# A change to a kernel

A Trainium2 kernel in raw Bass. Each change is traced through the code before it is run; then its result is given, and at the end why.

## The inputs

The reference program's inputs, by name, type and shape:

~~~text
x: float32 [6250, 64]
src: int32 [206250]
dst: int32 [206250]
edge_attr_4: float32 [206250, 4]
L0_gnn_WM: float32 [4, 128, 64]
L0_gnn_bM: float32 [4, 64]
L0_gnn_WU: float32 [4, 1216, 64]
L0_gnn_bU: float32 [4, 64]
L0_gnn_gamma_t: float32 [4, 64]
L0_gnn_beta_t: float32 [4, 64]
L0_gnn_Wmix: float32 [4, 64, 64]
L0_gnn_bmix: float32 [4, 64]
L0_gnn_gamma_o: float32 [4, 64]
L0_gnn_beta_o: float32 [4, 64]
~~~

## The kernel

This version passes the check below. Parts that the changes do not touch are left out, as marked.

~~~python
import math
from contextlib import ExitStack
import concourse.bass as bass
from concourse import mybir
F32, I32, BF16 = mybir.dt.float32, mybir.dt.int32, mybir.dt.bfloat16
ALU = mybir.AluOpType
ACT = mybir.ActivationFunctionType
AX = mybir.AxisListType
ds = bass.ds
P = 128
N = 6250
E = 206250
D = 64
LAYERS = 4
AGGS = 6
DELTA = 2.5
EPS = 1e-5
TILES = -(-N // P)
TT = TILES + 1
HALF = TT // 2
DUMMY = TILES
LAST = N - (TILES - 1) * P
FC = HALF * P
VALID = ((HALF - 1) * P + LAST, (HALF - 1) * P)
BLOCK = 550
BLOCKS = E // BLOCK
SEARCHES = TILES + 1
ROUND = 64
WIN_STEP, WIN = 16, ROUND + 16
WINDOWS = E // WIN_STEP + 1
WIN_DIRECT = (E - WIN) // WIN_STEP + 1
TAIL0 = WIN_DIRECT * WIN_STEP
TAIL_REAL = E - TAIL0
TAIL = (WINDOWS - WIN_DIRECT - 1) * WIN_STEP + WIN
GROUP, SLOTS = 7, 3
BODY = GROUP * SLOTS
ITERS = -(-(ROUND + -(-E // P)) // BODY)
COLS = ITERS * BODY
FLATC = COLS + ROUND
COUNTING = max(ROUND + 2, ITERS)
BIG_TILES = -(-(E // (ROUND + 1)) // P)
BIG_GROUP = 4
BINS = ROUND + 2
BT = BINS * TILES
SCAN_CHUNKS = 7
SCAN = BT // SCAN_CHUNKS
PAY = D + 4
HUGE = 3.0e38
WIDE = 4 * P
FULL = VALID[1] // WIDE
A_AB, A_U, A_U0, A_MIX, A_BM, A_COL = 0, 128, 704, 768, 832, 896
A_ALL = A_COL + 6
NU = 3 * AGGS // 2
W_AB, W_U0, W_MIX, W_BM, W_COL, W_U = 0, 256, 384, 512, 576, 582
W_ALL = W_U + (2 * NU + 1) * D
C_BMIX, C_GT, C_BT, C_GO, C_BO, C_BU = (W_COL + i for i in range(6))
PAIRS = [(5, 0), (1, 2), (4, 3)]
def build(nc, x, src, dst, WM, bM, WU, bU, gamma_t, beta_t, Wmix, bmix, gamma_o, beta_o, out):
    assert E == BLOCKS * BLOCK and BLOCKS <= 512
    assert BT == SCAN * SCAN_CHUNKS and SCAN <= 512 and VALID[1] == FULL * WIDE
    windows = nc.dram_tensor("windows", (WINDOWS, WIN), I32).ap()
    pos_d = nc.dram_tensor("pos_d", (TILES * P, PAY), F32).ap()
    table = nc.dram_tensor("table", (TILES * P, 2 * D), F32).ap()
    with ExitStack() as ctx:
        def sb(name, shape, dt=F32):
            return ctx.enter_context(nc.sbuf_tensor(name, shape, dt))
        def sem(name):
            return ctx.enter_context(nc.semaphore(name))
# ... lines 69 to 73 left out
        tiny = sb("tiny", [P, 1])
        epsc = sb("epsc", [P, 1])
        weights = sb("weights", [P, LAYERS + 1, A_ALL])
        W = sb("W", [P, W_ALL])
        flat = sb("flat", [P, 3, FLATC], I32)
        colo = sb("colo", [1, TT], I32)
        nid = sb("nid", [P, TILES], I32)
        rank_i = sb("rank_i", [P, TILES], I32)
        scal = sb("scal", [P, 8, TT])
        DEG, RDEN, HAS, AMP, ATT, TMP0, TMP1, LEN = (scal[:, k, :] for k in range(8))
        XP = sb("XP", [P, TILES, PAY])
        acc = sb("acc", [P, 2, TT, 2 * D])
        SS, MM = acc[:, 0, :, :], acc[:, 1, :, :]
        MS = sb("MS", [P, TT, 2 * D])
        B = sb("B", [P, TT, D])
        hT = sb("hT", [P, FC])
        HU = sb("HU", [P, TT, D])
        HUT = sb("HUT", [P, FC])
# ... lines 92 to 94 left out
        SM = sb("SM", [P, 2 * D])
        QM = sb("QM", [P, 2 * D])
        XB = sb("XB", [P, 3 * D])
        MMH = sb("MMH", [P, 2 * D])
        VS = sb("VS", [P, 2 * D])
        negid = sb("negid", [P, P])
        ident = D3[:, 0:P]
        WS = sb("WS", [P, P])
        sums_u = sb("sums_u", [P, HALF])
        sums_o = sb("sums_o", [P, FULL + 1])
        col = sb("col", [P, 16])
        Z = MS[:, :, :].rearrange("p t f -> p (t f)")[:, 0:FC]
        OT = MS[:, :, :].rearrange("p t f -> p (t f)")[:, FC:2 * FC]
        AGT = MS[:, 0:9, :].rearrange("p (c s) n -> p c (s n)", c=3)
        JUNK = HU[:, :, :].rearrange("p t f -> p (t f)")
        bank = [ctx.enter_context(nc.psum_tensor(f"bank{i}", [P, 512], F32)) for i in range(8)]
# ... lines 111 to 116 left out
        LT = sb("LT", [64, 1])
        LT2 = sb("LT2", [P, 1])
        used = [0]
        def small(n, dt=F32, rows=P):
            used[0] += n
            assert used[0] <= FC
            v = HUT[0:rows, used[0] - n:used[0]]
            return v if dt == F32 else v.bitcast(dt)
        nd = small(SEARCHES)
        ndi = small(SEARCHES, I32)
        c1 = small(SEARCHES)
        c2 = small(SEARCHES)
        blki = small(SEARCHES, I32)
        rp = small(SEARCHES)
        key = small(TILES)
        binsi = small(COUNTING, I32)
        start_i = small(TILES, I32)
        win_i = small(TILES, I32)
        offb = small(4 * TILES, I32).rearrange("p (k t) -> p k t", k=4)
        body_k = small(COUNTING)
        tail_i = small(TAIL, I32, rows=1)
        flatHU = HU[:, :, :].rearrange("p t f -> p (t f)")
# ... lines 139 to 147 left out
        flatMS = MS[:, :, :].rearrange("p t f -> p (t f)")
# ... lines 149 to 152 left out
        shrug = B[:, :, :].rearrange("p t f -> p (t f)")[:, 0:10 * BLOCK // 2].bitcast(BF16).rearrange("p (s b) -> p s b", b=BLOCK)
        onehot = flatMS[:, 4096:4096 + BT // 2].bitcast(BF16)
        before = flatMS[:, 0:BT]
        pack = acc[:, :, :, :].rearrange("p a t f -> p (a t f)")[:, 0:TT * 3 * ROUND].bitcast(I32).rearrange("p (t w) -> p t w", w=3 * ROUND)
        past = HU[:, 0:TILES, :].bitcast(I32)
        pay = XP
        names = ("passed big_reset big_mx big_mx2 big_ready big_found big_rows kb_done big_v big_next big_added ld_x ld_w ld_smp smp_done smp_ps c1_done win_st tail_ld "
                 "pool_c dve_c c2_done hot_done ps1 ps1_used ps2 rank_done pos_ld win_ld lenT lt_done colps colo_done "
                 "packed flat_done turns_done its_c sc_pos xp_act h0_done h0_ps h0_ev v a "
                 "w_now w_rest a_ps b_ps b_done tab_ready tab_sc idx_ready added cls "
                 "tile_in v_ps var_done vs_done turned agt hu_ps hut_done mean_done sq_done var_sum fold_ps "
                 "aff1 ws_done zb_done leaky mix_ps z_done ot_done aff2 r_done h_next root fin_ps fin_ev fin_sc").split()
        S = {n: sem(n) for n in names}
        gat = [sem(f"gathered{i}") for i in range(SLOTS)]
        blk_s = [sem(f"block_found{i}") for i in range(7)]
        def wait(eng, s, value):
            eng.wait_ge(S[s] if isinstance(s, str) else s, value)
            if not isinstance(value, int):
                eng.sem_inc(S["passed"])
        def chained(eng, name):
            n = [0]
            def step(ins):
                n[0] += 1
                ins.then_inc(S[name], 1)
                eng.wait_ge(S[name], n[0])
            return step
# ... lines 179 to 181 left out
        BIG_STEPS = 17
        STEPS_ALL = 8
        h3 = hT[:, :].rearrange("p (j n) -> p j n", n=P)
# ... lines 185 to 189 left out
        steps = [slice(m * WIDE, min((m + 1) * WIDE, FC)) for m in range(FULL + 1)]
        def load_offsets(dve, c0):
            _, values = nc.values_load_multi_w_load_instructions(
                flat[0:1, 2, ds(c0, GROUP)], engines=[mybir.EngineType.DVE], min_val=0, max_val=DUMMY * 2 * D,
                skip_runtime_bounds_check_because="flat holds tile numbers up to DUMMY, times 2 * D")
            return values
        @block.sync
        def _(sp):
            with nc.allow_non_contiguous_dma(reason="one sample of each block"):
                sp.dma_start(samples_i[0:1, :], bass.AP(dst.tensor, 0, [[E, 1], [BLOCK, BLOCKS]])).then_inc(S["ld_smp"], 16)
            sp.wait_ge(S["dve_c"], 1)
            full = N // TILES
            sp.dma_start(pay[0:full, :, 0:D], x[0:full * TILES, :].rearrange("(p i) f -> p i f", i=TILES)).then_inc(S["ld_x"], 16)
            rest = N - full * TILES
            sp.dma_start(pay[full:full + 1, 0:rest, 0:D], x[full * TILES:N, :].rearrange("(p i) f -> p i f", p=1)).then_inc(S["ld_x"], 16)
            even = WIN_DIRECT // 16 * 16
            sp.dma_start(windows[0:even, :], bass.AP(src.tensor, 0, [[WIN_STEP, even], [1, WIN]])).then_inc(S["win_st"], 16)
            sp.dma_start(windows[even:WIN_DIRECT, :],
                         bass.AP(src.tensor, even * WIN_STEP, [[WIN_STEP, WIN_DIRECT - even], [1, WIN]])).then_inc(S["win_st"], 16)
            sp.dma_start(tail_i[0:1, 0:TAIL_REAL], src[TAIL0:E].rearrange("(p f) -> p f", p=1)).then_inc(S["tail_ld"], 16)
            sp.wait_ge(S["tail_ld"], 16)
            for i in range(WINDOWS - WIN_DIRECT):
                sp.dma_start(windows[WIN_DIRECT + i:WIN_DIRECT + i + 1, :],
                             tail_i[0:1, i * WIN_STEP:i * WIN_STEP + WIN]).then_inc(S["win_st"], 16)
            sp.wait_ge(S["sc_pos"], 16 * TILES)
            sp.dma_start(XP[:, :, :], pos_d.rearrange("(t p) f -> p t f", p=P)).then_inc(S["pos_ld"], 16)
            sp.wait_ge(S["fin_sc"], 16 * TILES)
        @block.scalar
        def _(act):
            act.wait_ge(S["dve_c"], 1)
            for h in range(2):
                r = slice(64 * h, 64 * h + 64)
                w = weights[r, 0:LAYERS, :]
                act.dma_start(w[:, :, A_AB:A_AB + 64], WM[:, 0:64, :].rearrange("l k n -> k l n")).then_inc(S["ld_w"], 16)
                act.dma_start(w[:, :, A_AB + 64:A_AB + 128], WM[:, 64:128, :].rearrange("l k n -> k l n")).then_inc(S["ld_w"], 16)
                act.dma_start(w[:, :, A_U0:A_U0 + 64], WU[:, 0:64, :].rearrange("l k n -> k l n")).then_inc(S["ld_w"], 16)
                act.dma_start(w[:, :, A_MIX:A_MIX + 64], Wmix.rearrange("l k n -> k l n")).then_inc(S["ld_w"], 16)
                for c, pair in enumerate(PAIRS):
                    for s in range(3):
                        k0 = 64 + s * AGGS * D + pair[h] * D
                        o = A_U + c * 192 + s * 64
                        act.dma_start(w[:, :, o:o + 64], WU[:, k0:k0 + D, :].rearrange("l k n -> k l n")).then_inc(S["ld_w"], 16)
                with nc.allow_non_contiguous_dma(reason="one value per partition"):
                    for o, v in ((C_BMIX, bmix), (C_GT, gamma_t), (C_BT, beta_t), (C_GO, gamma_o), (C_BO, beta_o), (C_BU, bU)):
                        act.dma_start(w[:, :, A_COL - W_COL + o:A_COL - W_COL + o + 1], v.rearrange("l (k n) -> k l n", n=1)).then_inc(S["ld_w"], 16)
            act.dma_start(weights[:, 0:LAYERS, A_BM:A_BM + D], bass.AP(bM.tensor, 0, [[0, P], [D, LAYERS], [1, D]])).then_inc(S["ld_w"], 16)
            act.wait_ge(S["win_ld"], 1)
            nc.scalar.activation(TMP1, DEG, ACT.Ln, bias=onesf[:, 0:1]).then_inc(S["a"], 1)
            act.wait_ge(S["h0_done"], 1)
            nc.scalar.activation(c1[:, 0:TILES], c2[:, 0:TILES], ACT.Sqrt, bias=epsc[:, :], scale=1.0 / D).then_inc(S["a"], 1)
            for j in range(HALF):
                act.wait_ge(S["h0_ps"], j + 1)
                ins = nc.scalar.copy(hT[:, j * P:(j + 1) * P], bank[2 + j % 2][:, 0:P]).then_inc(S["h0_ev"], 1)
                if j % 4 == 3 or j == HALF - 1:
                    act.wait_ge(S["h0_ev"], j + 1)
                    act.sem_inc(S["h_next"])
            act.wait_ge(S["turns_done"], 1)
            with act.Fori(0, TT) as t:
                o = act.value_load(colo[0:1, ds(t, 1)], min_val=0, max_val=COLS)
                wait(act, "packed", t + 1)
                wait(act, "flat_done", t + 1)
                nc.scalar.copy(flat[:, :, ds(o, ROUND)],
                               pack[:, ds(t, 1), :].rearrange("p t (k j) -> p (t k) j", k=3)).then_inc(S["flat_done"], 1)
            its = act.value_load(turns[0:1, 0:1], min_val=1, max_val=ITERS)
            with act.Fori(0, LAYERS) as l:
                for m in range(FULL + 1):
                    t0, n = 8 * m, min(8, TT - 8 * m)
                    wait(act, "a_ps", l * (FULL + 1) + m + 1)
                    a3 = bank[5 + m % 2][:, 0:n * D].rearrange("p (t f) -> p t f", f=D)
                    nc.scalar.copy(MS[:, t0:t0 + n, 0:D], a3)
                    nc.scalar.activation(MS[:, t0:t0 + n, D:2 * D], a3, ACT.Square).then_inc(S["tab_ready"], 1)
                def tile(t):
                    k = l * TILES + t
                    at = ds(t, 1)
                    flat2 = lambda v: v[:, at, :].rearrange("p t f -> p (t f)")
                    end = act.value_load(colo[0:1, ds(t + 1, 1)], min_val=0, max_val=COLS)
                    wait(act, "added", l * its * BODY + end + 1)
                    s, q, b = sums[:, ds(t * (2 * D), D)], sums[:, ds(t * (2 * D) + D, D)], flat2(B)
                    nc.scalar.mul(QM[:, 0:D], q, RDEN[:, at])
                    nc.scalar.activation(QM[:, D:2 * D], s, ACT.Square, scale=RDEN[:, at])
                    nc.scalar.mul(XB[:, 0:D], b, DEG[:, at])
                    nc.scalar.mul(XB[:, D:2 * D], b, HAS[:, at])
                    nc.scalar.mul(XB[:, 2 * D:3 * D], b, HAS[:, at])
                    nc.scalar.mul(MMH[:, :], flat2(MM), HAS[:, at])
                    nc.scalar.mul(D3[:, P:2 * P], ident, AMP[:, at])
                    nc.scalar.mul(D3[:, 2 * P:3 * P], ident, ATT[:, at])
                    nc.scalar.copy(SM[:, 0:D], s)
                    nc.scalar.mul(SM[:, D:2 * D], s, RDEN[:, at]).then_inc(S["tile_in"], 1)
                    wait(act, "v_ps", k + 1)
                    nc.scalar.activation(VS[:, 0:D], bank[0][:, 0:D], ACT.Relu).then_inc(S["var_done"], 1)
                    wait(act, "var_done", k + 1)
                    nc.scalar.activation(VS[:, D:2 * D], VS[:, 0:D], ACT.Sqrt, bias=tiny[:, :]).then_inc(S["vs_done"], 1)
                    for c in range(3):
                        wait(act, "turned", 3 * k + c + 1)
                        nc.scalar.copy(AGT[:, c, :], bank[1 + c][:, 0:3 * P]).then_inc(S["agt"], 1)
# ... lines 285 to 295 left out
                def norm(n, src, scale2):
                    wait(act, "mean_done", l * 2 + n + 1)
                    nc.scalar.activation(JUNK[:, 0:VALID[1]], src[:, 0:VALID[1]], ACT.Square, bias=c_nmu,
                                         accum_out=c_sq[:, 0:1])
                    nc.scalar.activation(JUNK[0:64, rest], src[0:64, rest], ACT.Square, bias=c_nmu[0:64, :],
                                         accum_out=c_sq[0:64, 1:2]).then_inc(S["sq_done"], 1)
                    wait(act, "var_sum", l * 2 + n + 1)
                    nc.scalar.activation(c_std, c_var, ACT.Sqrt, bias=epsc[:, :], scale=scale2 / N).then_inc(S["root"], 1)
# ... lines 304 to 313 left out
        def _(pool):
# ... lines 315 to 338 left out
            for t in range(TILES):
                nc.gpsimd.indirect_dma_start(pack[:, t, 0:WIN], None, windows,
                                             bass.IndirectOffsetOnAxis(ap=win_i[:, t:t + 1], axis=0)).then_inc(blk_s[t // 7], 16)
            pool.wait_ge(S["turns_done"], 1)
            more = pool.value_load(extra[0:1, 0:1], min_val=0, max_val=E // ROUND)
            its = pool.value_load(turns[0:1, 0:1], min_val=1, max_val=ITERS)
            with pool.Fori(0, LAYERS) as l:
                for t in range(TILES):
                    if t % 8 == 0:
                        wait(pool, "tab_ready", l * (FULL + 1) + t // 8 + 1)
                    nc.gpsimd.indirect_dma_start(table, bass.IndirectOffsetOnAxis(ap=nid[:, t:t + 1], axis=0),
                                                 MS[:, t, :], None).then_inc(S["tab_sc"], 16)
                wait(pool, "tab_sc", l * (16 * TILES) + 16 * TILES)
# ... lines 352 to 364 left out
                            nc.gpsimd.inc_swdge_sem([S["big_found"], S["big_rows"]], [16, 16 * ROUND], mode="sub")
                            pool.sem_inc(S["big_reset"])
                    pool.sem_inc(S["passed"])
# ... lines 368 to 379 left out
        def _(dve):
            step = chained(dve, "v")
            def take_next_table_weights(l):
                now = weights[:, l:l + 1, :] if isinstance(l, int) else weights[:, ds(l, 1), :]
                now = now.rearrange("p l w -> p (l w)")
                for h in range(2):
                    r = slice(64 * h, 64 * h + 64)
                    nc.vector.tensor_copy(W[r, W_AB + 64 * h:W_AB + 64 * h + 64], now[r, A_AB:A_AB + D])
                    nc.vector.tensor_copy(W[r, W_AB + P + 64 * h:W_AB + P + 64 * h + 64], now[r, A_AB + D:A_AB + 2 * D])
                nc.vector.tensor_copy(W[:, W_BM:W_BM + D], now[:, A_BM:A_BM + D]).then_inc(S["w_now"], 1)
            nc.vector.memset(onesf[:, :], 1.0)
            nc.vector.memset(ones_bf[:, :], 1.0)
            nc.vector.memset(tiny[:, :], 1e-30)
            nc.vector.memset(epsc[:, :], EPS)
            nc.vector.memset(tail_i[0:1, :], 0)
            nc.vector.memset(W[:, :], 0.0)
            nc.vector.memset(sums_u[:, :], 0.0)
            nc.vector.memset(sums_o[:, :], 0.0)
            nc.vector.memset(col[:, :], 0.0)
            nc.vector.memset(scal[:, :, :], 0.0)
            nc.vector.memset(flat[:, 0:2, :], 0)
            nc.vector.memset(flat[:, 2, :], DUMMY * 2 * D)
            nc.vector.memset(pack[:, DUMMY, 0:2 * ROUND], 0)
            nc.vector.memset(weights[:, LAYERS, :], 0.0)
            nc.vector.memset(pay[96:128, :, :], 0.0).then_inc(S["dve_c"], 1)
            dve.wait_ge(S["dve_c"], 1)
            nc.vector.nop().then_inc(S["flat_done"], 1)
            nc.vector.nop().then_inc(S["big_added"], 1)
            nc.vector.nop().then_inc(S["added"], 1)
            nc.vector.nop().then_inc(S["hut_done"], 1)
            dve.wait_ge(S["ld_smp"], 16)
            nc.vector.tensor_copy(samples[0:1, :], samples_i[0:1, :]).then_inc(S["smp_done"], 1)
            dve.wait_ge(S["pool_c"], 6)
            nc.vector.tensor_copy(binsf[:, :], binsi[:, :])
            nc.vector.tensor_scalar(below_bf[:, :], junk[:, 0:P], -1.0, None, ALU.mult)
            step(nc.vector.tensor_copy(nd[:, :], ndi[:, :]))
            nc.vector.tensor_scalar(negid[:, :], ident, -1.0, None, ALU.mult)
# ... lines 417 to 420 left out
            dve.wait_ge(S["smp_ps"], 1)
            for i in range(SEARCHES):
                ins = nc.vector.tensor_scalar(shrug[:, i % 10, 0:BLOCKS], bank[7][:, 0:BLOCKS], nd[:, i:i + 1], 0.0,
                                              ALU.is_lt, ALU.add, accum_out=c1[:, i:i + 1])
                if i % 10 == 9:
                    step(ins)
                    r = slice(i - 9, i + 1)
                    step(nc.vector.tensor_scalar(c1[:, r], c1[:, r], -1.0, 0.0, ALU.add, ALU.max))
                    nc.vector.tensor_copy(blki[:, r], c1[:, r]).then_inc(S["c1_done"], 1)
# ... lines 430 to 461 left out
            nc.vector.tensor_copy(rank_i[:, :], c2[:, 0:TILES]).then_inc(S["rank_done"], 1)
            dve.wait_ge(S["pos_ld"], 16)
            XC = XP[:, :, :].rearrange("p t f -> p f t")
            nc.vector.tensor_copy(DEG[:, 0:TILES], XC[:, D + 2, :])
# ... lines 466 to 471 left out
            x3 = XP[:, :, 0:D]
            h0 = B[:, 0:TILES, :]
            b3 = [P, TILES, D]
            mean, dev = c1[:, 0:TILES], c2[:, 0:TILES]
            sq3 = flatMS[:, 0:TILES * D].rearrange("p (t f) -> p t f", f=D)
            nc.vector.memset(B[:, TILES, :], 0.0)
            step(nc.vector.tensor_reduce(mean, x3, AX.X, ALU.add))
            step(nc.vector.tensor_scalar(mean, mean, 1.0 / D, None, ALU.mult))
            step(nc.vector.tensor_tensor(h0, x3, mean.unsqueeze(2).to_broadcast(b3), ALU.subtract))
            step(nc.vector.tensor_tensor(sq3, h0, h0, ALU.mult))
            nc.vector.tensor_reduce(dev, sq3, AX.X, ALU.add).then_inc(S["h0_done"], 1)
            dve.wait_ge(S["ld_w"], 16 * (2 * (4 + NU + 6) + 1))
            take_next_table_weights(0)
            dve.wait_ge(S["lenT"], 1)
            nc.vector.tensor_reduce(LT[0:TILES, :], bank[0][0:TILES, 0:P], AX.X, ALU.max).then_inc(S["lt_done"], 1)
            nc.vector.tensor_reduce(LT2[:, :], DEG, AX.X, ALU.max).then_inc(S["big_mx"], 1)
            dve.wait_ge(S["a"], 2)
            step(nc.vector.reciprocal(rp[:, 0:TILES], mean))
            step(nc.vector.tensor_tensor(h0, h0, rp[:, 0:TILES].unsqueeze(2).to_broadcast(b3), ALU.mult))
            nc.vector.tensor_scalar(B[:, :, :], B[:, :, :], 0.0, None, ALU.max).then_inc(S["h0_done"], 1)
            dve.wait_ge(S["big_mx2"], 1)
            step(nc.vector.tensor_reduce(LT2[0:1, :], bank[0][0:1, P:2 * P], AX.X, ALU.max))
            step(nc.vector.tensor_scalar(extra[0:1, :], LT2[0:1, :], -1.0, 0.0, ALU.add, ALU.max))
# ... lines 495 to 501 left out
            nc.vector.tensor_copy(turns[0:1, :], turns_f[0:1, :]).then_inc(S["turns_done"], 1)
# ... lines 503 to 527 left out
            nc.vector.tensor_copy(idx[:, :], flat[:, 0, 0:BODY]).then_inc(S["idx_ready"], SLOTS)
# ... lines 529 to 535 left out
                        def step(ins):
                            count[0] += 1
                            ins.then_inc(S["big_v"], 1)
                            wait(dve, "big_v", n * BIG_STEPS + count[0])
# ... lines 540 to 565 left out
                            nc.vector.tensor_copy(big_idx, nxt[:, ds(q * BIG_GROUP, BIG_GROUP)]).then_inc(S["big_next"], 1)
# ... lines 567 to 576 left out
                    nc.vector.tensor_scalar(kb[:, :], kb[:, :], float(ROUND), None, ALU.add).then_inc(S["kb_done"], 1)
# ... lines 578 to 581 left out
                def step(ins):
                    n_step[0] += 1
                    ins.then_inc(S["cls"], 1)
                    wait(dve, "cls", l * STEPS_ALL + n_step[0])
# ... lines 586 to 597 left out
                nc.vector.tensor_copy(W[:, W_COL:W_U], now[:, A_COL:A_ALL]).then_inc(S["w_rest"], 1)
# ... lines 599 to 620 left out
                def norm(n, parts, scale2, gam, bet):
                    wait(dve, "fold_ps", l * 5 + 2 * n + 1 + (n > 0))
                    step(nc.vector.tensor_reduce(c_sum, bank[7][:, 0:parts], AX.X, ALU.add))
                    nc.vector.tensor_scalar(c_nmu, c_sum, -1.0 / N, None, ALU.mult).then_inc(S["mean_done"], 1)
                    wait(dve, "fold_ps", l * 5 + 2 * n + 2 + (n > 0))
                    nc.vector.tensor_reduce(c_var, bank[7][:, 0:2], AX.X, ALU.add).then_inc(S["var_sum"], 1)
                    wait(dve, "root", l * 2 + n + 1)
                    step(nc.vector.reciprocal(c_rstd, c_std))
                    step(nc.vector.tensor_scalar(c_scale, c_rstd, W[:, gam:gam + 1], math.sqrt(scale2), ALU.mult, ALU.mult))
                    return nc.vector.scalar_tensor_tensor(c_bias, c_nmu, c_scale, W[:, bet:bet + 1], ALU.mult, ALU.add)
# ... lines 631 to 653 left out
                    nc.vector.tensor_tensor(hT[:, r], OT[:, r], hT[:, r], ALU.add).then_inc(S["h_next"], 1)
# ... lines 655 to 661 left out
        def _(pe):
            pe.wait_ge(S["smp_done"], 1)
            pe.wait_ge(S["dve_c"], 1)
            nc.tensor.matmul(bank[7][:, 0:BLOCKS], onesf[0:1, 0:P], samples[0:1, :], start=True, stop=True).then_inc(S["smp_ps"], 1)
            pe.wait_ge(S["hot_done"], 1)
            for k in range(SCAN_CHUNKS):
                nc.tensor.matmul(bank[k][:, 0:SCAN], ones_bf[:, :], onehot[:, k * SCAN:(k + 1) * SCAN],
                                 start=True, stop=True).then_inc(S["ps1"], 1)
            for k in range(SCAN_CHUNKS):
                pe.wait_ge(S["ps1_used"], k + 1)
                nc.tensor.matmul(bank[k][:, 0:SCAN], below_bf[:, :], onehot[:, k * SCAN:(k + 1) * SCAN],
                                 start=True, stop=True).then_inc(S["ps2"], 1)
            pe.wait_ge(S["win_ld"], 1)
            nc.tensor.transpose(bank[0][0:TILES, 0:P], LEN[:, 0:TILES], ident).then_inc(S["lenT"], 1)
            pe.wait_ge(S["lt_done"], 1)
            nc.tensor.matmul(bank[1][0:1, 0:TT], LT[0:TILES, :], prefix[0:TILES, :], start=True, stop=True).then_inc(S["colps"], 1)
            pe.wait_ge(S["big_mx"], 1)
            nc.tensor.transpose(bank[0][0:1, P:2 * P], LT2[:, :], ident).then_inc(S["big_mx2"], 1)
            pe.wait_ge(S["h0_done"], 2)
            for j in range(HALF):
                if j >= 2:
                    pe.wait_ge(S["h0_ev"], j - 1)
                nc.tensor.transpose(bank[2 + j % 2][:, 0:P], B[:, 2 * j:2 * j + 2, :], ident).then_inc(S["h0_ps"], 1)
            with pe.Fori(0, LAYERS) as l:
                def project(out_bank, w, ready, done):
                    for m, r in enumerate(steps):
                        if ready == "tab_ready":
                            wait(pe, "h_next", l * len(steps) + m + 1)
                        if m >= 2:
                            wait(pe, ready, l * (FULL + 1) + m - 1)
                        for j in range(r.start // P, r.stop // P):
                            o = (j % 4) * P
                            ins = nc.tensor.matmul(bank[out_bank + m % 2][:, o:o + P], h3[:, j, :], W[:, w:w + P], start=True, stop=True)
                        ins.then_inc(S[done], 1)
                wait(pe, "w_now", l + 1)
                project(5, W_AB, "tab_ready", "a_ps")
                project(1, W_AB + P, "b_done", "b_ps")
                wait(pe, "b_done", (l + 1) * (FULL + 1))
                wait(pe, "w_rest", l + 1)
                def tile(t, half, last):
                    k = l * TILES + t
                    wait(pe, "tile_in", k + 1)
                    nc.tensor.matmul(bank[0][:, 0:D], ident, QM[:, 0:D], start=True, stop=False)
                    nc.tensor.matmul(bank[0][:, 0:D], negid[:, :], QM[:, D:2 * D], start=False, stop=True).then_inc(S["v_ps"], 1)
                    nc.tensor.matmul(bank[1][:, 0:3 * P], SM[:, :], D3[:, :], start=True, stop=False)
                    nc.tensor.matmul(bank[1][:, 0:3 * P], XB[:, 0:2 * D], D3[:, :], start=False, stop=True).then_inc(S["turned"], 1)
                    nc.tensor.matmul(bank[2][:, 0:3 * P], MMH[:, :], D3[:, :], start=True, stop=False)
                    nc.tensor.matmul(bank[2][:, 0:3 * P], XB[:, D:3 * D], D3[:, :], start=False, stop=True).then_inc(S["turned"], 1)
                    wait(pe, "vs_done", k + 1)
                    nc.tensor.matmul(bank[3][:, 0:3 * P], VS[:, :], D3[:, :], start=True, stop=True).then_inc(S["turned"], 1)
                    for c in range(3):
                        wait(pe, "agt", 3 * k + c + 1)
                        for i in range(3):
                            w = W_U + (2 * (3 * c + i) + (1 - half)) * D
                            ins = nc.tensor.matmul(bank[4][:, 0:P], W[:, w:w + P], AGT[:, c, i * P:(i + 1) * P],
                                                   start=False, stop=last and c == 2 and i == 2)
                    if last:
                        ins.then_inc(S["hu_ps"], 1)
                def own(j):
                    nc.tensor.matmul(bank[4][:, 0:P], W[:, W_U0:W_U0 + P], hT[:, ds(j * P, P)], start=True, stop=False)
# ... lines 722 to 749 left out
_INS = ["x", "src", "dst", "WM", "bM", "WU", "bU", "gamma_t", "beta_t", "Wmix", "bmix", "gamma_o", "beta_o"]
def kernel(**inputs):
# ... lines 752 to 756 left out
    for name in _INS:
        a = np.ascontiguousarray(inputs[name if name in ("x", "src", "dst") else "L0_gnn_" + name])
        arrays[f"in_{name}"] = a
        args.append(nc.dram_tensor(f"in_{name}", a.shape, mybir.dt.from_np(a.dtype), kind="ExternalInput").ap())
    out = nc.dram_tensor("out_x", (N, D), F32, kind="ExternalOutput").ap()
# ... lines 762 to 765 left out
~~~

## The check

Each version is built for the chip and then run in the instruction-level simulator with its race detector on. The run must end, and the outputs must be finite and agree with the reference within bounds. A version can fail by a data race, a semaphore race, a deadlock, NaN or inf, wrong values, a read of memory that it has not written, or a refusal by the build. The simulator fills memory that was never written with NaN and refuses most reads of bytes that still belong to an earlier tile. The race detector takes semaphore waits and drains, with what follows from them, as order. Queue order serves between TensorE's matmuls and transposes, except in the row-tile case below; on another engine it does not order a compute instruction's write after an earlier compute instruction's read, whatever the distance. It also counts as data races, when nothing orders them, two engines on one PSUM bank and 32-partition quadrant, reads included; two matmuls from different row tiles of one tiling mode into one bank and quadrant; and two Pool instructions in which different Q7 cores both read or both write the same 16 partitions, the cores being counted from each operand's start partition. A wait on an engine's compute instruction covers its earlier compute instructions. Most reads of SBUF or PSUM bytes last written under another tensor's name are refused, padding included.

## Change 1, to the kernel above

~~~diff
--- before.py
+++ after.py
@@ -128,6 +128,7 @@
         c2 = small(SEARCHES)
         blki = small(SEARCHES, I32)
         rp = small(SEARCHES)
+        ndh = small(SEARCHES)
         key = small(TILES)
         binsi = small(COUNTING, I32)
         start_i = small(TILES, I32)
@@ -150,16 +151,18 @@
         samples = flatHU[0:1, BLOCKS:2 * BLOCKS]
         found = flatMS[:, 0:7 * BLOCK].rearrange("p (s b) -> p s b", b=BLOCK).bitcast(I32)
         junk = flatMS[:, 7 * BLOCK:7 * BLOCK + P]
-        shrug = B[:, :, :].rearrange("p t f -> p (t f)")[:, 0:10 * BLOCK // 2].bitcast(BF16).rearrange("p (s b) -> p s b", b=BLOCK)
+        flatB = B[:, :, :].rearrange("p t f -> p (t f)")
+        shrug = flatB[:, 0:10 * BLOCK // 2].bitcast(BF16).rearrange("p (s b) -> p s b", b=BLOCK)
+        signs = flatB[:, 5 * BLOCK:5 * BLOCK + BLOCKS].bitcast(BF16).rearrange("p (s b) -> p s b", s=2)
         onehot = flatMS[:, 4096:4096 + BT // 2].bitcast(BF16)
         before = flatMS[:, 0:BT]
         pack = acc[:, :, :, :].rearrange("p a t f -> p (a t f)")[:, 0:TT * 3 * ROUND].bitcast(I32).rearrange("p (t w) -> p t w", w=3 * ROUND)
         past = HU[:, 0:TILES, :].bitcast(I32)
         pay = XP
-        names = ("passed big_reset big_mx big_mx2 big_ready big_found big_rows kb_done big_v big_next big_added ld_x ld_w ld_smp smp_done smp_ps c1_done win_st tail_ld "
+        names = ("passed big_reset big_mx big_mx2 big_ready big_found big_rows kb_done big_v big_next big_added ld_x ld_w ld_smp smp_done smp_ps ndh_done c1_ps c1_done win_st tail_ld "
                  "pool_c dve_c c2_done hot_done ps1 ps1_used ps2 rank_done pos_ld win_ld lenT lt_done colps colo_done "
                  "packed flat_done turns_done its_c sc_pos xp_act h0_done h0_ps h0_ev v a "
-                 "w_now w_rest a_ps b_ps b_done tab_ready tab_sc idx_ready added cls "
+                 "w_now w_rest a_ps b_ps b_done tab_ready tab_first tab_sc idx_ready added cls "
                  "tile_in v_ps var_done vs_done turned agt hu_ps hut_done mean_done sq_done var_sum fold_ps "
                  "aff1 ws_done zb_done leaky mix_ps z_done ot_done aff2 r_done h_next root fin_ps fin_ev fin_sc").split()
         S = {n: sem(n) for n in names}
@@ -202,6 +205,23 @@
             sp.dma_start(pay[0:full, :, 0:D], x[0:full * TILES, :].rearrange("(p i) f -> p i f", i=TILES)).then_inc(S["ld_x"], 16)
             rest = N - full * TILES
             sp.dma_start(pay[full:full + 1, 0:rest, 0:D], x[full * TILES:N, :].rearrange("(p i) f -> p i f", p=1)).then_inc(S["ld_x"], 16)
+            for h in range(2):
+                r = slice(64 * h, 64 * h + 64)
+                w = weights[r, 0:LAYERS, :]
+                sp.dma_start(w[:, :, A_AB:A_AB + 64], WM[:, 0:64, :].rearrange("l k n -> k l n")).then_inc(S["ld_w"], 16)
+                sp.dma_start(w[:, :, A_AB + 64:A_AB + 128], WM[:, 64:128, :].rearrange("l k n -> k l n")).then_inc(S["ld_w"], 16)
+                sp.dma_start(w[:, :, A_U0:A_U0 + 64], WU[:, 0:64, :].rearrange("l k n -> k l n")).then_inc(S["ld_w"], 16)
+                sp.dma_start(w[:, :, A_MIX:A_MIX + 64], Wmix.rearrange("l k n -> k l n")).then_inc(S["ld_w"], 16)
+                for c, pair in enumerate(PAIRS):
+                    for s in range(3):
+                        k0 = 64 + s * AGGS * D + pair[h] * D
+                        o = A_U + c * 192 + s * 64
+                        sp.dma_start(w[:, :, o:o + 64], WU[:, k0:k0 + D, :].rearrange("l k n -> k l n")).then_inc(S["ld_w"], 16)
+                with nc.allow_non_contiguous_dma(reason="one value per partition"):
+                    for o, v in ((C_BMIX, bmix), (C_GT, gamma_t), (C_BT, beta_t), (C_GO, gamma_o), (C_BO, beta_o), (C_BU, bU)):
+                        sp.dma_start(w[:, :, A_COL - W_COL + o:A_COL - W_COL + o + 1], v.rearrange("l (k n) -> k l n", n=1)).then_inc(S["ld_w"], 16)
+            sp.dma_start(weights[:, 0:LAYERS, A_BM:A_BM + D], bass.AP(bM.tensor, 0, [[0, P], [D, LAYERS], [1, D]])).then_inc(S["ld_w"], 16)
+            sp.wait_ge(S["c2_done"], SEARCHES)
             even = WIN_DIRECT // 16 * 16
             sp.dma_start(windows[0:even, :], bass.AP(src.tensor, 0, [[WIN_STEP, even], [1, WIN]])).then_inc(S["win_st"], 16)
             sp.dma_start(windows[even:WIN_DIRECT, :],
@@ -211,38 +231,41 @@
             for i in range(WINDOWS - WIN_DIRECT):
                 sp.dma_start(windows[WIN_DIRECT + i:WIN_DIRECT + i + 1, :],
                              tail_i[0:1, i * WIN_STEP:i * WIN_STEP + WIN]).then_inc(S["win_st"], 16)
+            sp.wait_ge(S["tab_ready"], FULL + 1)
+            sp.dma_start(table.rearrange("(p i) f -> p i f", i=TILES), MS[:, 0:TILES, :]).then_inc(S["tab_first"], 16)
             sp.wait_ge(S["sc_pos"], 16 * TILES)
-            sp.dma_start(XP[:, :, :], pos_d.rearrange("(t p) f -> p t f", p=P)).then_inc(S["pos_ld"], 16)
+            sp.dma_start(XP[:, :, :], pos_d.rearrange("(p t) f -> p t f", t=TILES)).then_inc(S["pos_ld"], 16)
             sp.wait_ge(S["fin_sc"], 16 * TILES)
         @block.scalar
         def _(act):
-            act.wait_ge(S["dve_c"], 1)
-            for h in range(2):
-                r = slice(64 * h, 64 * h + 64)
-                w = weights[r, 0:LAYERS, :]
-                act.dma_start(w[:, :, A_AB:A_AB + 64], WM[:, 0:64, :].rearrange("l k n -> k l n")).then_inc(S["ld_w"], 16)
-                act.dma_start(w[:, :, A_AB + 64:A_AB + 128], WM[:, 64:128, :].rearrange("l k n -> k l n")).then_inc(S["ld_w"], 16)
-                act.dma_start(w[:, :, A_U0:A_U0 + 64], WU[:, 0:64, :].rearrange("l k n -> k l n")).then_inc(S["ld_w"], 16)
-                act.dma_start(w[:, :, A_MIX:A_MIX + 64], Wmix.rearrange("l k n -> k l n")).then_inc(S["ld_w"], 16)
-                for c, pair in enumerate(PAIRS):
-                    for s in range(3):
-                        k0 = 64 + s * AGGS * D + pair[h] * D
-                        o = A_U + c * 192 + s * 64
-                        act.dma_start(w[:, :, o:o + 64], WU[:, k0:k0 + D, :].rearrange("l k n -> k l n")).then_inc(S["ld_w"], 16)
-                with nc.allow_non_contiguous_dma(reason="one value per partition"):
-                    for o, v in ((C_BMIX, bmix), (C_GT, gamma_t), (C_BT, beta_t), (C_GO, gamma_o), (C_BO, beta_o), (C_BU, bU)):
-                        act.dma_start(w[:, :, A_COL - W_COL + o:A_COL - W_COL + o + 1], v.rearrange("l (k n) -> k l n", n=1)).then_inc(S["ld_w"], 16)
-            act.dma_start(weights[:, 0:LAYERS, A_BM:A_BM + D], bass.AP(bM.tensor, 0, [[0, P], [D, LAYERS], [1, D]])).then_inc(S["ld_w"], 16)
+            def to_features(turn):
+                act.wait_ge(S["h0_done"], 2 * turn + 1)
+                nc.scalar.activation(c1[:, 0:TILES], c2[:, 0:TILES], ACT.Sqrt, bias=epsc[:, :], scale=1.0 / D).then_inc(S["a"], 1)
+                for j in range(HALF):
+                    act.wait_ge(S["h0_ps"], turn * HALF + j + 1)
+                    nc.scalar.copy(hT[:, j * P:(j + 1) * P], bank[2 + j % 2][:, 0:P]).then_inc(S["h0_ev"], 1)
+                    if turn == 1 and (j % 4 == 3 or j == HALF - 1):
+                        act.wait_ge(S["h0_ev"], HALF + j + 1)
+                        act.sem_inc(S["h_next"])
+            def to_table(m, l):
+                t0, n = 8 * m, min(8, TT - 8 * m)
+                wait(act, "a_ps", l * (FULL + 1) + m + 1)
+                a3 = bank[5 + m % 2][:, 0:n * D].rearrange("p (t f) -> p t f", f=D)
+                nc.scalar.copy(MS[:, t0:t0 + n, 0:D], a3)
+                nc.scalar.activation(MS[:, t0:t0 + n, D:2 * D], a3, ACT.Square).then_inc(S["tab_ready"], 1)
+            act.wait_ge(S["smp_ps"], 1)
+            act.wait_ge(S["ndh_done"], 1)
+            for i in range(SEARCHES):
+                if i >= 2:
+                    act.wait_ge(S["c1_ps"], i - 1)
+                nc.scalar.activation(signs[:, i % 2, :], bank[7][:, 0:BLOCKS], ACT.Sign, bias=ndh[:, i:i + 1], scale=-1.0,
+                                     accum_out=c1[:, i:i + 1]).then_inc(S["c1_ps"], 1)
+            to_features(0)
+            for m in range(FULL + 1):
+                to_table(m, 0)
             act.wait_ge(S["win_ld"], 1)
             nc.scalar.activation(TMP1, DEG, ACT.Ln, bias=onesf[:, 0:1]).then_inc(S["a"], 1)
-            act.wait_ge(S["h0_done"], 1)
-            nc.scalar.activation(c1[:, 0:TILES], c2[:, 0:TILES], ACT.Sqrt, bias=epsc[:, :], scale=1.0 / D).then_inc(S["a"], 1)
-            for j in range(HALF):
-                act.wait_ge(S["h0_ps"], j + 1)
-                ins = nc.scalar.copy(hT[:, j * P:(j + 1) * P], bank[2 + j % 2][:, 0:P]).then_inc(S["h0_ev"], 1)
-                if j % 4 == 3 or j == HALF - 1:
-                    act.wait_ge(S["h0_ev"], j + 1)
-                    act.sem_inc(S["h_next"])
+            to_features(1)
             act.wait_ge(S["turns_done"], 1)
             with act.Fori(0, TT) as t:
                 o = act.value_load(colo[0:1, ds(t, 1)], min_val=0, max_val=COLS)
@@ -252,12 +275,9 @@
                                pack[:, ds(t, 1), :].rearrange("p t (k j) -> p (t k) j", k=3)).then_inc(S["flat_done"], 1)
             its = act.value_load(turns[0:1, 0:1], min_val=1, max_val=ITERS)
             with act.Fori(0, LAYERS) as l:
-                for m in range(FULL + 1):
-                    t0, n = 8 * m, min(8, TT - 8 * m)
-                    wait(act, "a_ps", l * (FULL + 1) + m + 1)
-                    a3 = bank[5 + m % 2][:, 0:n * D].rearrange("p (t f) -> p t f", f=D)
-                    nc.scalar.copy(MS[:, t0:t0 + n, 0:D], a3)
-                    nc.scalar.activation(MS[:, t0:t0 + n, D:2 * D], a3, ACT.Square).then_inc(S["tab_ready"], 1)
+                with act.If(l > 0):
+                    for m in range(FULL + 1):
+                        to_table(m, l)
                 def tile(t):
                     k = l * TILES + t
                     at = ds(t, 1)
@@ -342,13 +362,15 @@
             pool.wait_ge(S["turns_done"], 1)
             more = pool.value_load(extra[0:1, 0:1], min_val=0, max_val=E // ROUND)
             its = pool.value_load(turns[0:1, 0:1], min_val=1, max_val=ITERS)
+            pool.wait_ge(S["tab_first"], 16)
             with pool.Fori(0, LAYERS) as l:
-                for t in range(TILES):
-                    if t % 8 == 0:
-                        wait(pool, "tab_ready", l * (FULL + 1) + t // 8 + 1)
-                    nc.gpsimd.indirect_dma_start(table, bass.IndirectOffsetOnAxis(ap=nid[:, t:t + 1], axis=0),
-                                                 MS[:, t, :], None).then_inc(S["tab_sc"], 16)
-                wait(pool, "tab_sc", l * (16 * TILES) + 16 * TILES)
+                with pool.If(l > 0):
+                    for t in range(TILES):
+                        if t % 8 == 0:
+                            wait(pool, "tab_ready", l * (FULL + 1) + t // 8 + 1)
+                        nc.gpsimd.indirect_dma_start(table, bass.IndirectOffsetOnAxis(ap=nid[:, t:t + 1], axis=0),
+                                                     MS[:, t, :], None).then_inc(S["tab_sc"], 16)
+                    wait(pool, "tab_sc", l * (16 * TILES))
                 with pool.If(more > 0):
                     with pool.Fori(0, more) as k:
                         with pool.Fori(0, BIG_TILES) as t:
@@ -387,46 +409,66 @@
                     nc.vector.tensor_copy(W[r, W_AB + 64 * h:W_AB + 64 * h + 64], now[r, A_AB:A_AB + D])
                     nc.vector.tensor_copy(W[r, W_AB + P + 64 * h:W_AB + P + 64 * h + 64], now[r, A_AB + D:A_AB + 2 * D])
                 nc.vector.tensor_copy(W[:, W_BM:W_BM + D], now[:, A_BM:A_BM + D]).then_inc(S["w_now"], 1)
+            def clear():
+                nc.vector.memset(tiny[:, :], 1e-30)
+                nc.vector.memset(epsc[:, :], EPS)
+                nc.vector.memset(tail_i[0:1, :], 0)
+                nc.vector.memset(W[:, :], 0.0)
+                nc.vector.memset(sums_u[:, :], 0.0)
+                nc.vector.memset(sums_o[:, :], 0.0)
+                nc.vector.memset(col[:, :], 0.0)
+                nc.vector.memset(scal[:, :, :], 0.0)
+                nc.vector.memset(flat[:, 0:2, :], 0)
+                nc.vector.memset(flat[:, 2, :], DUMMY * 2 * D)
+                nc.vector.memset(pack[:, DUMMY, 0:2 * ROUND], 0)
+                step(nc.vector.memset(weights[:, LAYERS, :], 0.0))
+                nc.vector.nop().then_inc(S["flat_done"], 1)
+                nc.vector.nop().then_inc(S["big_added"], 1)
+                nc.vector.nop().then_inc(S["added"], 1)
+                nc.vector.nop().then_inc(S["hut_done"], 1)
+            def layer_norm(turn):
+                x3 = XP[:, :, 0:D]
+                h0 = B[:, 0:TILES, :]
+                b3 = [P, TILES, D]
+                mean, dev = c1[:, 0:TILES], c2[:, 0:TILES]
+                sq3 = flatMS[:, 0:TILES * D] if turn == 0 else flatHU[:, 0:TILES * D]
+                sq3 = sq3.rearrange("p (t f) -> p t f", f=D)
+                step(nc.vector.tensor_reduce(mean, x3, AX.X, ALU.add))
+                step(nc.vector.tensor_scalar(mean, mean, 1.0 / D, None, ALU.mult))
+                if turn == 0:
+                    nc.vector.memset(B[:, TILES, :], 0.0)
+                else:
+                    dve.wait_ge(S["h0_ev"], HALF)
+                step(nc.vector.tensor_tensor(h0, x3, mean.unsqueeze(2).to_broadcast(b3), ALU.subtract))
+                step(nc.vector.tensor_tensor(sq3, h0, h0, ALU.mult))
+                nc.vector.tensor_reduce(dev, sq3, AX.X, ALU.add).then_inc(S["h0_done"], 1)
+                dve.wait_ge(S["a"], 2 * turn + 1)
+                step(nc.vector.reciprocal(rp[:, 0:TILES], mean))
+                step(nc.vector.tensor_tensor(h0, h0, rp[:, 0:TILES].unsqueeze(2).to_broadcast(b3), ALU.mult))
+                nc.vector.tensor_scalar(B[:, :, :], B[:, :, :], 0.0, None, ALU.max).then_inc(S["h0_done"], 1)
             nc.vector.memset(onesf[:, :], 1.0)
             nc.vector.memset(ones_bf[:, :], 1.0)
-            nc.vector.memset(tiny[:, :], 1e-30)
-            nc.vector.memset(epsc[:, :], EPS)
-            nc.vector.memset(tail_i[0:1, :], 0)
-            nc.vector.memset(W[:, :], 0.0)
-            nc.vector.memset(sums_u[:, :], 0.0)
-            nc.vector.memset(sums_o[:, :], 0.0)
-            nc.vector.memset(col[:, :], 0.0)
-            nc.vector.memset(scal[:, :, :], 0.0)
-            nc.vector.memset(flat[:, 0:2, :], 0)
-            nc.vector.memset(flat[:, 2, :], DUMMY * 2 * D)
-            nc.vector.memset(pack[:, DUMMY, 0:2 * ROUND], 0)
-            nc.vector.memset(weights[:, LAYERS, :], 0.0)
             nc.vector.memset(pay[96:128, :, :], 0.0).then_inc(S["dve_c"], 1)
-            dve.wait_ge(S["dve_c"], 1)
-            nc.vector.nop().then_inc(S["flat_done"], 1)
-            nc.vector.nop().then_inc(S["big_added"], 1)
-            nc.vector.nop().then_inc(S["added"], 1)
-            nc.vector.nop().then_inc(S["hut_done"], 1)
             dve.wait_ge(S["ld_smp"], 16)
             nc.vector.tensor_copy(samples[0:1, :], samples_i[0:1, :]).then_inc(S["smp_done"], 1)
             dve.wait_ge(S["pool_c"], 6)
             nc.vector.tensor_copy(binsf[:, :], binsi[:, :])
             nc.vector.tensor_scalar(below_bf[:, :], junk[:, 0:P], -1.0, None, ALU.mult)
             step(nc.vector.tensor_copy(nd[:, :], ndi[:, :]))
+            nc.vector.tensor_scalar(ndh[:, :], nd[:, :], -0.5, None, ALU.add).then_inc(S["ndh_done"], 1)
             nc.vector.tensor_scalar(negid[:, :], ident, -1.0, None, ALU.mult)
             nc.vector.tensor_copy(fold[:, 0:64], ident[:, 0:64])
             step(nc.vector.tensor_copy(fold[:, 64:128], ident[:, 64:128]))
             nc.vector.tensor_tensor(fold[:, 0:64], ident[:, 0:64], ident[:, 64:128], ALU.add)
             step(nc.vector.tensor_tensor(fold[:, 64:128], ident[:, 0:64], ident[:, 64:128], ALU.add))
-            dve.wait_ge(S["smp_ps"], 1)
-            for i in range(SEARCHES):
-                ins = nc.vector.tensor_scalar(shrug[:, i % 10, 0:BLOCKS], bank[7][:, 0:BLOCKS], nd[:, i:i + 1], 0.0,
-                                              ALU.is_lt, ALU.add, accum_out=c1[:, i:i + 1])
-                if i % 10 == 9:
-                    step(ins)
-                    r = slice(i - 9, i + 1)
-                    step(nc.vector.tensor_scalar(c1[:, r], c1[:, r], -1.0, 0.0, ALU.add, ALU.max))
-                    nc.vector.tensor_copy(blki[:, r], c1[:, r]).then_inc(S["c1_done"], 1)
+            for g in range(SEARCHES // 10):
+                dve.wait_ge(S["c1_ps"], 10 * g + 10)
+                r = slice(10 * g, 10 * g + 10)
+                step(nc.vector.tensor_scalar(c1[:, r], c1[:, r], 0.5, 0.5 * BLOCKS - 1.0, ALU.mult, ALU.add))
+                step(nc.vector.tensor_scalar(c1[:, r], c1[:, r], 0.0, None, ALU.max))
+                nc.vector.tensor_copy(blki[:, r], c1[:, r]).then_inc(S["c1_done"], 1)
+                if g == 1:
+                    clear()
             for i in range(SEARCHES):
                 dve.wait_ge(blk_s[i % 7], 16 * (i // 7 + 1))
                 if i >= 10:
@@ -459,7 +501,13 @@
                 step(nc.vector.tensor_tensor(before[:, r], before[:, r], bank[k][:, 0:SCAN], ALU.add))
             step(nc.vector.tensor_tensor(before, before, onehot, ALU.mult))
             step(nc.vector.tensor_reduce(c2[:, 0:TILES], before.rearrange("p (c i) -> p i c", i=TILES), AX.X, ALU.add))
-            nc.vector.tensor_copy(rank_i[:, :], c2[:, 0:TILES]).then_inc(S["rank_done"], 1)
+            step(nc.vector.tensor_copy(rank_i[:, :], c2[:, 0:TILES]))
+            nc.vector.tensor_scalar(start_i[:, :], rank_i[:, :], P.bit_length() - 1, None, ALU.arith_shift_right)
+            step(nc.vector.tensor_scalar(win_i[:, :], rank_i[:, :], P - 1, None, ALU.bitwise_and))
+            nc.vector.scalar_tensor_tensor(rank_i[:, :], win_i[:, :], float(TILES), start_i[:, :], ALU.mult, ALU.add).then_inc(S["rank_done"], 1)
+            dve.wait_ge(S["ld_w"], 16 * (2 * (4 + NU + 6) + 1))
+            take_next_table_weights(0)
+            layer_norm(0)
             dve.wait_ge(S["pos_ld"], 16)
             XC = XP[:, :, :].rearrange("p t f -> p f t")
             nc.vector.tensor_copy(DEG[:, 0:TILES], XC[:, D + 2, :])
@@ -469,26 +517,10 @@
             for k in range(4):
                 nc.vector.tensor_scalar(offb[:, k, :], start_i[:, :], 8 >> k, None, ALU.bitwise_and)
             nc.vector.tensor_copy(nid[:, :], XC[:, D, :])
-            x3 = XP[:, :, 0:D]
-            h0 = B[:, 0:TILES, :]
-            b3 = [P, TILES, D]
-            mean, dev = c1[:, 0:TILES], c2[:, 0:TILES]
-            sq3 = flatMS[:, 0:TILES * D].rearrange("p (t f) -> p t f", f=D)
-            nc.vector.memset(B[:, TILES, :], 0.0)
-            step(nc.vector.tensor_reduce(mean, x3, AX.X, ALU.add))
-            step(nc.vector.tensor_scalar(mean, mean, 1.0 / D, None, ALU.mult))
-            step(nc.vector.tensor_tensor(h0, x3, mean.unsqueeze(2).to_broadcast(b3), ALU.subtract))
-            step(nc.vector.tensor_tensor(sq3, h0, h0, ALU.mult))
-            nc.vector.tensor_reduce(dev, sq3, AX.X, ALU.add).then_inc(S["h0_done"], 1)
-            dve.wait_ge(S["ld_w"], 16 * (2 * (4 + NU + 6) + 1))
-            take_next_table_weights(0)
+            layer_norm(1)
             dve.wait_ge(S["lenT"], 1)
             nc.vector.tensor_reduce(LT[0:TILES, :], bank[0][0:TILES, 0:P], AX.X, ALU.max).then_inc(S["lt_done"], 1)
             nc.vector.tensor_reduce(LT2[:, :], DEG, AX.X, ALU.max).then_inc(S["big_mx"], 1)
-            dve.wait_ge(S["a"], 2)
-            step(nc.vector.reciprocal(rp[:, 0:TILES], mean))
-            step(nc.vector.tensor_tensor(h0, h0, rp[:, 0:TILES].unsqueeze(2).to_broadcast(b3), ALU.mult))
-            nc.vector.tensor_scalar(B[:, :, :], B[:, :, :], 0.0, None, ALU.max).then_inc(S["h0_done"], 1)
             dve.wait_ge(S["big_mx2"], 1)
             step(nc.vector.tensor_reduce(LT2[0:1, :], bank[0][0:1, P:2 * P], AX.X, ALU.max))
             step(nc.vector.tensor_scalar(extra[0:1, :], LT2[0:1, :], -1.0, 0.0, ALU.add, ALU.max))
@@ -660,6 +692,18 @@
                                         XPx[:, 2 * j:2 * j + n, :], ALU.add).then_inc(S["fin_ev"], 1)
         @block.tensor
         def _(pe):
+            def to_features(turn):
+                pe.wait_ge(S["h0_done"], 2 * turn + 2)
+                for j in range(HALF):
+                    if turn or j >= 2:
+                        pe.wait_ge(S["h0_ev"], turn * HALF + j - 1)
+                    nc.tensor.transpose(bank[2 + j % 2][:, 0:P], B[:, 2 * j:2 * j + 2, :], ident).then_inc(S["h0_ps"], 1)
+            def project(m, out_bank, w, done):
+                r = steps[m]
+                for j in range(r.start // P, r.stop // P):
+                    o = (j % 4) * P
+                    ins = nc.tensor.matmul(bank[out_bank + m % 2][:, o:o + P], h3[:, j, :], W[:, w:w + P], start=True, stop=True)
+                ins.then_inc(S[done], 1)
             pe.wait_ge(S["smp_done"], 1)
             pe.wait_ge(S["dve_c"], 1)
             nc.tensor.matmul(bank[7][:, 0:BLOCKS], onesf[0:1, 0:P], samples[0:1, :], start=True, stop=True).then_inc(S["smp_ps"], 1)
@@ -671,31 +715,34 @@
                 pe.wait_ge(S["ps1_used"], k + 1)
                 nc.tensor.matmul(bank[k][:, 0:SCAN], below_bf[:, :], onehot[:, k * SCAN:(k + 1) * SCAN],
                                  start=True, stop=True).then_inc(S["ps2"], 1)
+            to_features(0)
+            for m, r in enumerate(steps):
+                pe.wait_ge(S["h0_ev"], r.stop // P)
+                if m >= 2:
+                    pe.wait_ge(S["tab_ready"], m - 1)
+                project(m, 5, W_AB, "a_ps")
             pe.wait_ge(S["win_ld"], 1)
             nc.tensor.transpose(bank[0][0:TILES, 0:P], LEN[:, 0:TILES], ident).then_inc(S["lenT"], 1)
             pe.wait_ge(S["lt_done"], 1)
             nc.tensor.matmul(bank[1][0:1, 0:TT], LT[0:TILES, :], prefix[0:TILES, :], start=True, stop=True).then_inc(S["colps"], 1)
             pe.wait_ge(S["big_mx"], 1)
             nc.tensor.transpose(bank[0][0:1, P:2 * P], LT2[:, :], ident).then_inc(S["big_mx2"], 1)
-            pe.wait_ge(S["h0_done"], 2)
-            for j in range(HALF):
-                if j >= 2:
-                    pe.wait_ge(S["h0_ev"], j - 1)
-                nc.tensor.transpose(bank[2 + j % 2][:, 0:P], B[:, 2 * j:2 * j + 2, :], ident).then_inc(S["h0_ps"], 1)
+            to_features(1)
+            pe.wait_ge(S["turns_done"], 1)
+            pe.wait_ge(S["h0_ev"], 2 * HALF)
             with pe.Fori(0, LAYERS) as l:
-                def project(out_bank, w, ready, done):
-                    for m, r in enumerate(steps):
-                        if ready == "tab_ready":
-                            wait(pe, "h_next", l * len(steps) + m + 1)
+                wait(pe, "w_now", l + 1)
+                with pe.If(l > 0):
+                    for m in range(FULL + 1):
+                        wait(pe, "h_next", l * len(steps) + m + 1)
                         if m >= 2:
-                            wait(pe, ready, l * (FULL + 1) + m - 1)
-                        for j in range(r.start // P, r.stop // P):
-                            o = (j % 4) * P
-                            ins = nc.tensor.matmul(bank[out_bank + m % 2][:, o:o + P], h3[:, j, :], W[:, w:w + P], start=True, stop=True)
-                        ins.then_inc(S[done], 1)
-                wait(pe, "w_now", l + 1)
-                project(5, W_AB, "tab_ready", "a_ps")
-                project(1, W_AB + P, "b_done", "b_ps")
+                            wait(pe, "tab_ready", l * (FULL + 1) + m - 1)
+                        project(m, 5, W_AB, "a_ps")
+                for m in range(FULL + 1):
+                    wait(pe, "h_next", l * len(steps) + m + 1)
+                    if m >= 2:
+                        wait(pe, "b_done", l * (FULL + 1) + m - 1)
+                    project(m, 1, W_AB + P, "b_ps")
                 wait(pe, "b_done", (l + 1) * (FULL + 1))
                 wait(pe, "w_rest", l + 1)
                 def tile(t, half, last):
~~~

### Trace

1. Hunks in order.
- `ndh = small(SEARCHES)`: 50 more columns of `HUT`.
- `signs`: bf16 view [128,2,375] of `B` at floats 2750..3125, after `shrug` (0..2750).
- New semaphores `ndh_done`, `c1_ps`, `tab_first`.
- SP takes the weight DMAs (`ld_w`), waits `c2_done`, stores `MS[:, 0:TILES, :]` to `table` after `tab_ready` 7, and loads `pos_d` as `(p t)`.
- ACT: Sign search on bank 7 into `c1`; `to_features(0)`, `to_table(m, 0)`, Ln, `to_features(1)`; the loop's table part under `If(l > 0)`.
- Pool: waits `tab_first`; scatter under `If(l > 0)`; `tab_sc` target `l*16*TILES`.
- DVE: `clear()` moved into the `c1` loop at g == 1; `layer_norm(turn)`; `ndh`; `rank_i` remapped through `start_i`, `win_i`; `take_next_table_weights(0)` and `layer_norm(0)` before `pos_ld`.
- PE: `to_features(0)` and `project(m, 5, ...)` early; `to_features(1)`; the loop restructured.

2. Constants: TILES 49, TT 50, HALF 25, FC 3200, BLOCKS 375, SEARCHES 50, FULL 3072/512 = 6, seven `steps`. `signs` ends at 3125, inside `B`'s 3200 floats.

3. Sign search. `ndh` is written after `step(tensor_copy(nd...))`, and ACT waits `ndh_done` and `smp_ps`. sign(nd − 0.5 − s) is +1 for s < nd and −1 otherwise, so the sum is 2c − 375. Then 0.5·sum + 186.5 = c − 1, the old value. Slot `i % 2` is rewritten after `c1_ps >= i-1`: at i=2 this covers i=0, at i=49 it covers i=47. DVE group g touches `c1[:, 10g:10g+10]` after `c1_ps >= 10g+10`, while ACT writes later columns. Only ACT reads bank 7 now. This part closes.

4. `clear()` and its readers. `tail_i`: SP waits `c2_done` 50, which DVE raises after the `step` that ends `clear()`. `weights[:, LAYERS, :]` is disjoint from the DMA targets `0:LAYERS`. `epsc` is first read after `h0_done` 1, later on DVE. The nops follow a completed `step`, as before. Pool's setup lines are left out, so its use of anything formerly covered by `dve_c` cannot be traced.

5. Rank remap. `start_i = rank >> 7`, `win_i = rank & 127`, row = p·49 + t, which matches the `(p t)` load. The last instruction writes `rank_i` after a `step` on the `bitwise_and`, and that wait covers the earlier shift too. The later reuse of `start_i`, `win_i` comes after several further `step` waits.

6. Counters. `h0_done`: turn 0 gives 1, 2; turn 1 gives 3, 4; ACT waits 1 and 3, PE waits 2 and 4. `a`: Sqrt 1, Ln 2, Sqrt 3; DVE waits 1 and 3. `h0_ps` and `h0_ev` run to 50. PE turn 1, j=0 waits `h0_ev >= 24`, the copy j=23 out of bank 3, but it writes bank 2, last read by copy j=24. Is that open? PE already waited `h0_ev >= r.stop // P` = 25 at m=6, so it is closed. `tab_sc` at l=1 is 784 for 49 scatters. `a_ps` and `tab_ready` give 7 per layer as before. No printed wait lacks its increments: `lenT` follows `win_ld`, and `pos_ld` needs only `tab_ready` 7 and `sc_pos`.

7. `XP` reload. DVE's reads of `XP` in `layer_norm(0)` precede `h0_done` 2. PE's transposes follow that, then `a_ps`, then `tab_ready` 7, which SP waits on before the `pos_ld` DMA. The write after read is ordered. The table store reads `MS` after all seven `to_table` calls, and turn 1 puts `sq3` in `flatHU`, away from it. `hT` in turn 1 is overwritten after ACT has seen `a_ps` 7.

8. `W` against the early projection. DVE now runs:
`dve.wait_ge(S["ld_w"], ...)`, `take_next_table_weights(0)`, `layer_norm(0)`.
The copies write `W[r, W_AB + 64*h ...]` and raise `w_now` to 1. PE's early `project(m, 5, W_AB, "a_ps")` reads `W[:, 0:128]` with no `w_now` wait printed before it. Is the read ordered anyway? PE's `to_features(0)` waits `h0_done >= 2`, raised by the last DVE instruction of `layer_norm(0)`. A wait on an engine's compute instruction covers its earlier compute instructions, so the copies are covered. The memset of `W` in `clear()` was waited by its `step`. Closed by `pe.wait_ge(S["h0_done"], 2 * turn + 2)`.

9. Scratch reuse in `layer_norm(0)`. `mean = c1[:, 0:49]` and `dev = c2[:, 0:49]`: the last read of `c2` is under `step(tensor_copy(rank_i, c2))`. `sq3 = flatMS[:, 0:3136]` overlaps `before` (0..3234), whose reduce was stepped. `memset(B[:, TILES, :])` covers floats 3136..3200, beyond `signs`. `h0` covers `shrug` and `signs`; DVE waited `c1_ps` 50. `rp` is overwritten by the reciprocal, now before `pos_ld`. Previously that write came after `pos_ld`, and so after the `sc_pos` scatters. Whether ACT or Pool still reads `rp`, `c1` or `c2` for the payload columns lies in lines left out; the printed ACT code has no such read.

10. Payload scatter. Pool scatters `pay = XP` to `pos_d` after `rank_done`, reading `XP` while DVE reads it in `layer_norm(0)`. Both are reads. `ld_x` was needed before the payload scatter; DVE's own wait on `ld_x` is not printed. In the old code DVE's first printed read of `XP[:, :, 0:D]` came after `pos_ld`. Now `tensor_reduce(mean, x3, ...)` reads bytes written by the two `ld_x` DMAs, and the printed wait before it is `ld_w`. Those weight DMAs are issued after the `ld_x` ones on SP, but the Trainium skill's "DMA: Bandwidth & Descriptors" states that completion is not FIFO per issuing engine. An `ld_x` wait exists somewhere, since neither ACT, PE nor SP shows it; it is in Pool's or DVE's left-out lines. If only Pool waits, `layer_norm(0)` has no chain from it. The deciding lines are left out.

11. PSUM banks early. PE's transposes into banks 2/3 and projections into 5/6 follow `h0_done` 2, which covers DVE's reads of `bank[k]` in the scan. ACT reads banks 5/6 after `a_ps`; m ≥ 2 waits `tab_ready >= m-1`. In the loop at l=0, `project(m, 1, ...)` writes banks 1/2 after `turns_done` and `h0_ev` 50, the two waits added for `colps` and the last copy.

12. Turn 1 on DVE. `mean` rewrites `c1`, last read by the stepped reciprocal. `h0` is rewritten after `h0_ev >= 25`, which follows PE's reads of `B`; the preceding ReLU write of `B` is covered by the steps. `c2` was read by ACT's Sqrt, covered by `a` 1. `sq3` in `HU` precedes the `past` use later on DVE. Pad rows of `XP` are zero from the memset, so turn 0 stays finite. Table row p·49 + i equals node id, as `x` is loaded.

13. Weighing. Every printed ordering closes, the counters balance and the search arithmetic reproduces the old values. The riskiest new access among printed lines is the early read of `W`, closed by the `h0_done` 2 wait. The unresolved place is DVE's read of `XP` against `ld_x`, with `rp` second, both decided by unseen lines; a fault there would show as a data race. The printed lines show no certain fault, so the forecast is a pass with real doubt.

Verdict before the run: it passes the check (chance of passing: 57 in 100).

### Result

The version passed the check.

## Why change 1 passed

A near version failed with a data race:

~~~text
PsumBankConflict: PSUM bank conflict (core 0): PE WRITE(bank2) and the earlier Activation READ(bank2) both use PSUM bank 2, partitions 0-31, and nothing orders them: the earlier instruction is Activation instruction #117 and engine PE is only synchronized with Activation instructions through #115.
Prior Instruction I-350 : ACT TensorCopy wait:S[h0_ps]>=50 out=[dt.float32@hT_set+3072:[[3200, 128], [1, 128]]] in=[dt.float32@bank2_set:[[512, 128], [1, 128]]]  update:S[h0_ev]++1
[cut]
~~~

From that version to this one:

~~~diff
--- before.py
+++ after.py
@@ -730,4 +730,5 @@
             to_features(1)
             pe.wait_ge(S["turns_done"], 1)
+            pe.wait_ge(S["h0_ev"], 2 * HALF)
             with pe.Fori(0, LAYERS) as l:
                 wait(pe, "w_now", l + 1)
~~~

The weak point is PSUM bank 2 at layer 0. ACT's last copy of `to_features(1)`, j = 24, reads `bank[2 + j % 2]`, which is bank 2. That is I-350: it waits `h0_ps>=50` and writes `hT` at 3072 = 24·128.

The message cuts off the PE instruction. It is likely `project(m, 1, W_AB + P, "b_ps")` at m = 1, which writes bank 1 + 1 = 2. Without the added line, PE holds `h0_ev >= 48` from its last transpose (25 + 24 − 1), which covers copy j = 22, and `h_next >= 2`, which covers copy j = 7. Copy 22 lies two before copy 24, which fits #115 against #117.

In the original kernel, `project(5, W_AB, "tab_ready", "a_ps")` ran first and waited `h_next` up to 7, raised only after the last copy. The change puts that projection under `pe.If(l > 0)`, so layer 0 loses this protection. `pe.wait_ge(S["h0_ev"], 2 * HALF)` restores it, since 50 is the count of the last copy.

The rule comes from the check and the message: two engines on one bank and quadrant need a wait between them. The Trainium skill's "PSUM — Partial Sum Buffer" agrees: such overlap raises a collision error and readers can get wrong data. On the chip: not run.

The trace in hindsight. Step 11 decided it by naming `h0_ev` 50 before the bank 1/2 projection. It did not count what PE held without it (48), and step 13 ranked the `W` read as riskiest.

False steps:
- Step 3, "Only ACT reads bank 7 now": DVE's `norm` still reads `bank[7][:, 0:parts]`.
- Step 6, "needs only `tab_ready` 7 and `sc_pos`": SP first waits `dve_c` 1, `c2_done` 50 and `tail_ld` 16.

Steps resting on left-out lines include step 4 (who raises `c2_done`), step 6 (who raises `win_ld` and `sc_pos`, among others), steps 9 and 10, step 11's tie of `turns_done` to `colps`, and step 12's order of `sq3` before the `past` use, which is not printed. The pass settles the `ld_x` and `rp` doubts for the simulator: no race was reported there.

To carry over. When a phase is hoisted out of a loop and its first trip is skipped by an `If`, list the waits that trip used to perform. Check that the next TensorE write to each PSUM bank still follows the other engine's last read of that bank.
